# A change to a kernel

A Trainium2 kernel in Tile. Each change is traced through the code before it is run; then its result is given, and at the end why.

## The inputs

The reference program's inputs, by name, type and shape:

~~~text
L0_attn_inputs: float32 [16, 256, 128]
L0_attn_Wq: float32 [128, 32]
L0_attn_Wk: float32 [128, 32]
L0_attn_Wvdown: float32 [128, 32]
L0_attn_Wvup: float32 [32, 128]
L0_ffn_w_gate: int32 [384, 128]
L0_ffn_w_up: int32 [384, 128]
L0_ffn_w_down: int32 [128, 384]
L1_attn_Wq: float32 [4, 128, 128]
L1_attn_Wk: float32 [4, 128, 128]
L1_attn_Wv: float32 [4, 128, 128]
L1_attn_Wo: float32 [4, 128, 128]
L1_attn_bo: float32 [4, 128]
L1_attn_ln1_g: float32 [4, 128]
L1_attn_ln1_b: float32 [4, 128]
L1_attn_W1: float32 [4, 128, 512]
L1_attn_b1: float32 [4, 512]
L1_attn_W2: float32 [4, 512, 128]
L1_attn_b2: float32 [4, 128]
L1_attn_ln2_g: float32 [4, 128]
L1_attn_ln2_b: float32 [4, 128]
L1_ffn_phi: float32 [128, 64, 32]
L1_ffn_W: float32 [64, 128, 128]
L1_ffn_b: float32 [64, 128]
L2_attn_Wq: float32 [128, 128]
L2_attn_Wk: float32 [128, 128]
L2_attn_Wv: float32 [128, 128]
L2_attn_Wo: float32 [128, 128]
L2_ffn_w1: float32 [128, 512]
L2_ffn_b1: float32 [512]
L2_ffn_w2: float32 [512, 128]
L2_ffn_b2: float32 [128]
L3_attn_in_proj_w: float32 [128, 512]
L3_attn_conv_w: float32 [256, 4]
L3_attn_conv_b: float32 [256]
L3_attn_B_proj_w: float32 [128, 1024]
L3_attn_C_proj_w: float32 [128, 1024]
L3_attn_dt_bias: float32 [16]
L3_attn_A_log: float32 [16]
L3_attn_D_param: float32 [16]
L3_attn_out_proj_w: float32 [256, 128]
L3_attn_resid_mix_m: float32 [2, 128]
L3_attn_mamba_scale: float32 [128]
L3_attn_m_fc_w: float32 [128, 512]
L3_attn_m_proj_w: float32 [512, 128]
L3_attn_m_mlp_scale: float32 [128]
L3_attn_resid_mix_a: float32 [2, 128]
L3_attn_q_w: float32 [128, 128]
L3_attn_k_w: float32 [128, 32]
L3_attn_v_w: float32 [128, 32]
L3_attn_o_w: float32 [128, 128]
L3_attn_q_gain: float32 [16]
L3_attn_attn_scale: float32 [128]
L3_attn_a_fc_w: float32 [128, 512]
L3_attn_a_proj_w: float32 [512, 128]
L3_attn_a_mlp_scale: float32 [128]
L3_ffn_gate_w: float32 [128, 8]
L3_ffn_w1: float32 [8, 128, 512]
L3_ffn_w2: float32 [8, 512, 128]
~~~

## The kernel

This version passes the check below. Parts that the changes do not touch are left out, as marked.

~~~python
import math
from contextlib import ExitStack, contextmanager
import numpy as np
import concourse.bass as bass
import concourse.tile as tile
from concourse import mybir
from concourse._compat import with_exitstack
F32 = mybir.dt.float32
I32 = mybir.dt.int32
BF16 = mybir.dt.bfloat16
AF = mybir.ActivationFunctionType
ALU = mybir.AluOpType
AX = mybir.AxisListType
PSUM = bass.MemoryType.PSUM
NB, SEQ, P, D = 16, 256, 128, 128
NG, NT, GT = 8, 4, 512
BANKS = {"mm": 2, "s": 2, "o": 2, "t": 2}
MAMBA_BANKS = {"s": 6, "o": 2, "mm": "s", "t": "s"}
LAST_BANKS = {"s": 5, "sum": 2, "xin": 1, "mm": "s", "t": "s"}
ONE_RING = {"s": 8, "mm": "s", "t": "s"}
RING_BANKS = {"s": 7, "o": 1, "mm": "s", "t": "s"}
NEG = -(2.0**100)
SCAN_HEADS = [8 * c + 2 * j + u for c in range(2) for u in range(2) for j in range(4)]
LN_EPS = 1e-5
RMS_EPS = float(np.finfo(np.float32).eps)
class Pack:
    def __init__(self):
        self.parts, self.at, self.n = [], {}, 0
    def add(self, name, a):
        a = np.asarray(a)
        a = a.reshape(a.shape[0], -1)
        self.at[name] = (self.n, a.shape[1])
        self.n += a.shape[1]
        self.parts.append(a)
    def array(self):
        return np.ascontiguousarray(np.concatenate(self.parts, axis=1))
def rows_to_partitions(w):
    w = np.asarray(w)
    return w.reshape(-1, P, w.shape[1]).transpose(1, 0, 2)
def heads_padded(w):
    out = np.zeros((D, 4, 32), w.dtype)
    out[:, :, :16] = w.reshape(D, 4, 16)
    return out.reshape(D, 128)
def constants():
# ... lines 45 to 52 left out
    c.add("iota", np.tile((p % 64).astype(f), (P, 1)))
# ... lines 54 to 62 left out
    for name, fn in (("cos", np.cos), ("sin", np.sin)):
        c.add(name, np.tile(fn(ang).astype(f).reshape(2, P, 4).transpose(1, 0, 2), (1, 2, 1)))
    return c
def attention_constants():
    p = np.arange(P) % 32
    c = Pack()
    c.add("sel", ((p[:, None] < 12) & (p[:, None] % 4 == np.arange(4)[None, :])).astype(np.float32))
    c.add("rows", np.tile((p[:, None] < 12).astype(np.float32), (1, P)))
    return c
# ... lines 72 to 141 left out
def idle(n):
    for _ in range(n):
        yield
def bc(ap, axis, n):
    ap = ap.unsqueeze(axis)
    shape = list(ap.shape)
    shape[axis] = n
    return ap.to_broadcast(shape)
class Ctx:
    def __init__(self, tc, const, work, psum):
        self.tc, self.nc = tc, tc.nc
        self.c, self.work, self.psum = const, work, psum
        self.turn = 0
        self.banks = {}
        self.cb = {}
    def t(self, shape, tag, bufs=None, pool=None, dt=F32):
        return (pool or self.work).tile(list(shape), dt, tag=tag, name=tag, bufs=bufs)
    def ps(self, tag):
        if isinstance(self.banks[tag], str):
            tag = self.banks[tag]
        return self.psum.tile([P, 512], F32, tag=tag, name="ps_" + tag, bufs=self.banks[tag])
    def interleave(self, steps, depth, lead, order=1):
        steps, active = list(steps), []
        leads = [lead] * len(steps) if isinstance(lead, int) else list(lead)
        while steps or active:
            if steps and len(active) < depth and (not active or active[-1][1] >= active[-1][2]):
                active.append([steps.pop(0), 0, leads.pop(0)])
            for a in active[::order]:
                a[1] += 1
                if next(a[0], self) is self:
                    active.remove(a)
    def copy(self, out, in_):
        self.turn += 1
        if self.turn % 2:
            self.nc.vector.tensor_copy(out, in_)
        else:
            self.nc.scalar.copy(out, in_)
    def rsqrt(self, out, in_, scale, eps):
        n = int(np.prod(in_.shape[1:]))
        g = self.nc.gpsimd
        g.tensor_scalar(out, in_, scale, eps, ALU.mult, ALU.add)
        g.tensor_tensor(out, out, self.mhalf[:, :n], ALU.pow)
    def stats(self, src, kept=""):
        v = self.nc.vector
        bufs = 1 if kept else 6
        st = self.t([P, NT, 6], "ln_st", 3)
        mv = self.t([P, NT, 2], "ln_mv" + kept, bufs)
        for k in range(NT):
            v.bn_stats(out=st[:, k, :], in_=src[:, k, :])
        for k in range(NT):
            v.bn_aggr(out=mv[:, k, :], in_=st[:, k, :])
        rs = self.t([P, NT], "ln_rs" + kept, bufs)
        self.rsqrt(rs, mv[:, :, 1], 1.0, LN_EPS)
        return mv, rs
    def normed(self, out, src, mv, rs):
        for k in range(NT):
            self.nc.vector.tensor_scalar(
                out[:, k, :], src[:, k, :], mv[:, k, 0:1], rs[:, k : k + 1], ALU.subtract, ALU.mult
            )
    def stats_nb(self, src, kept=None):
        mv, rs = self.stats(src)
        g = self.nc.gpsimd
        nb, to = kept or (self.t([P, NT], "ln_nb", 6), rs)
        g.tensor_scalar(nb, mv[:, :, 0], -1.0, None, ALU.mult)
        g.tensor_tensor(nb, nb, rs, ALU.mult)
        if kept:
            g.tensor_copy(to, rs)
        return nb, to
    def normed_act(self, out, src, nb, rs):
        for t in range(NT):
            self.nc.scalar.activation(
                out[:, t, :], src[:, t, :], AF.Identity, bias=nb[:, t : t + 1], scale=rs[:, t : t + 1]
            )
    def norm_to(self, out, src, wait=1):
        mv, rs = self.stats(src)
        for _ in range(wait):
            yield
        self.normed(out, src, mv, rs)
    def norm(self, src, tag, bufs=2, wait=1):
        out = self.t([P, NT, D], tag, bufs)
        yield from self.norm_to(out, src, wait)
        return out
    def residual(self, x, y, wait=1):
        n = yield from self.norm(y, "ln_y", 2, wait)
        self.nc.gpsimd.tensor_tensor(x, x, n, ALU.add)
    def rmsnorm(self, src, tag, bufs=2, wait=0):
# ... lines 228 to 232 left out
        rs = self.t([P, NT], "rms_rs", 3)
# ... lines 234 to 239 left out
    def transposed_ps(self, src, cols=slice(0, D)):
        out = self.ps("t")
        n = cols.stop - cols.start
        for k in range(NT):
            self.nc.tensor.transpose(out[:n, k * P : (k + 1) * P], src[:, k, cols], self.c["ident"])
        return out
    def transposed(self, src, tag, bufs=2, cols=slice(0, D)):
        n = cols.stop - cols.start
        ps = self.transposed_ps(src, cols)
        out = self.t([n, GT], tag, bufs)
        self.copy(out, ps[:n, :])
        return out
    def mm(self, out, lhsT, rhs, start=True, stop=True):
        self.nc.tensor.matmul(out, lhsT=lhsT, rhs=rhs, start=start, stop=stop, skip_group_check=True)
    def tokens_ps(self, xT, w):
        out = self.ps("mm").rearrange("p (t d) -> p t d", t=NT)
        xs = [xT] if len(xT.shape) == 2 else [xT[:, k, :] for k in range(xT.shape[1])]
        ws = [w] if len(w.shape) == 2 else [w[:, k, :] for k in range(w.shape[1])]
        for k in range(NT):
            for j, (a, b) in enumerate(zip(xs, ws, strict=True)):
                self.mm(out[:, k, :], a[:, k * P : (k + 1) * P], b, j == 0, j == len(xs) - 1)
        return out
    def tokens(self, xT, w, tag, bufs=2):
        ps = self.tokens_ps(xT, w)
        out = self.t([P, NT, D], tag, bufs)
        self.copy(out, ps)
        return out
    def attention_pools(self):
# ... lines 268 to 279 left out
        with self.tc.tile_pool(name="att", bufs=1) as pool:
# ... lines 281 to 284 left out
    def variants(self, src, tag):
        nc, mask = self.nc, self.c["head8"]
        out = self.t([P, 4, GT], tag, 2)
        for v in (0, 1):
            nc.scalar.activation(out[:, v, :], src, AF.Copy, scale=mask[:, v : v + 1])
        nc.gpsimd.tensor_tensor(out[:, 2:4, :], bc(src, 1, 2), bc(mask[:, 2:4], 2, GT), ALU.mult)
        return out
    def values_put(self, g, v, src):
        to = self.vm[g % 2][:, :, v, :].rearrange("p t (r n) -> p t r n", r=4)
        lo = 16 * (v % 2)
        self.nc.scalar.copy(to[:, :, :, lo : lo + 8], src)
    def turns(self, items):
        now = 0
        items = [[start, 0, steps] for start, steps in items]
        while items:
            for item in items[:]:
                for _ in range(min(3, now - item[0] + 1 - item[1])):
                    item[1] += 1
                    if next(item[2], self) is self:
                        items.remove(item)
                        break
            now += 1
    def attention_stage(self, head, early, first, tail, beside=iter(())):
        got = [{} for _ in range(NG)]
        heads = [head(g, got[g]) for g in range(NG)]
        for _ in range(first):
            next(heads[0])
        self.attention_pools()
        for _ in heads[0]:
            pass
        def batch(g, b):
            yield from self.attention(g, b, got[g])
            if b == 1:
                yield from tail(g, got[g]["yT"])
        items = [(12 * g + 6 * b, batch(g, b)) for g in range(NG) for b in range(2)]
        items = items[::-1] + [(12 * g - early, heads[g]) for g in range(1, NG)] + [(9, beside)]
        with self.tc.manual_schedule():
            self.turns(items)
# ... lines 323 to 417 left out
    def blocks_transposed(self, e, n, tag):
        tp = self.ps("t")
        for j in range(n):
            self.nc.tensor.transpose(tp[:, j * P : (j + 1) * P], e[:, j * P : (j + 1) * P], self.c["ident"])
        out = self.t([P, 512], tag, 3)
        self.nc.vector.tensor_copy(out[:, : n * P], tp[:, : n * P])
        return out
    def mlp_hidden(self, xT, w1, func, b1=None, bufs=2):
        out = self.t([P, 4, GT], "mlp_h", bufs)
        for f in range(4):
            ps = self.ps("s")
            self.mm(ps, w1[:, f * P : (f + 1) * P], xT)
            bias = 0.0 if b1 is None else b1[:, f : f + 1]
            self.nc.scalar.activation(out[:, f, :], ps, func, bias=bias)
        return out
# ... lines 433 to 456 left out
    def by_feature(src, tag):
        ps = k.transposed_ps(src)
        out = k.t([P, GT], tag, 2)
        nc.scalar.copy(out, ps)
        return out
    def scores(qk, b):
        s = k.ps("s")
        k.mm(s, ident, negs, True, False)
        for t in range(2):
            q = qk[0][:, (2 * b + t) * P : (2 * b + t + 1) * P]
            k.mm(s[:, t * SEQ : (t + 1) * SEQ], q, qk[1][:, b * SEQ : (b + 1) * SEQ], False, t == 1)
        return s
# ... lines 469 to 481 left out
    def weights(sc, nm):
        e = k.t([P, 512], "e", 4)
        sm = k.t([P, 2], "sm", 6)
        for t in range(2):
            sl = slice(t * SEQ, (t + 1) * SEQ)
            nc.scalar.activation(
                e[:, sl], sc[:, sl], AF.Exp, bias=nm[:, t : t + 1], scale=-scale, accum_out=sm[:, t : t + 1]
            )
        return e, sm
    def weights_T(e):
        tp = k.ps("s")
        for j in range(4):
            nc.tensor.transpose(tp[:, j * P : (j + 1) * P], e[:, j * P : (j + 1) * P], k.c["ident"])
        eT = k.t([P, 512], "eT", 3)
        nc.scalar.copy(eT, tp)
        return eT
    def product(eT, val, b):
        ps = k.ps("s")
        for t in range(2):
            for kb in range(2):
                at = (2 * t + kb) * P
                k.mm(ps[:, t * D : (t + 1) * D], eT[:, at : at + P], val[:, 2 * b + kb, :], kb == 0, kb == 1)
        return ps
    def divided(o, ps, sm, b):
        v.reciprocal(sm, sm)
        to = o[:, 2 * b : 2 * b + 2, :]
        v.tensor_tensor(to, ps[:, : 2 * D].rearrange("p (t d) -> p t d", t=2), bc(sm, 2, D), ALU.mult)
    def group(g):
        nb, rs = k.stats_nb(x[g])
# ... lines 511 to 546 left out
        mv, rs = k.stats(o)
# ... lines 548 to 551 left out
        nb, rs = k.stats_nb(x[g])
# ... lines 553 to 583 left out
        mv, rs = k.stats(y)
# ... lines 585 to 588 left out
        nb, rs = k.stats_nb(x[g])
# ... lines 590 to 603 left out
def rest_of_l0(k, x, z, y):
    yield from k.residual(x, y)
    yield
    nb, rs = k.stats_nb(x)
    yield
    k.normed_act(z, x, nb, rs)
# ... lines 610 to 624 left out
    def ffn(i, g):
        late = i == 3 and g in k.over
        yield from l1_ffn(k, z[g], ws[i], rows[f"b2{i}"], xn[g] if late else z[g])
        if i == 3 and not late:
            yield
            yield from k.residual(x[g], z[g])
            yield
            yield from then(g)
# ... lines 633 to 637 left out
    def beside(a, b):
        for _ in a:
            next(b, k)
            yield
    steps[0] = beside(steps[0], rest_of_l0(k, x[NG - 1], z[NG - 1], y7))
    k.interleave(steps, 5, leads, -1)
def l1_norm_T(k, z, g, b):
    xn = yield from k.norm(z, "xn")
    ps = k.transposed_ps(xn)
    out = k.t([P, GT], "xT", 2)
    k.nc.scalar.activation(out, ps, AF.Identity, bias=b, scale=g)
    return out
def l1_ffn(k, z, w, b2, out):
    hT = yield from l1_norm_T(k, z, w["ln2_g"], w["ln2_b"])
    k.nc.gpsimd.tensor_tensor(z, z, bc(b2, 1, NT), ALU.add)
# ... lines 653 to 663 left out
def l1_mix(k, z, w, bo, n, hT=None):
# ... lines 665 to 668 left out
    tiles = lambda b: [slice((2 * b + t) * P, (2 * b + t + 1) * P) for t in range(2)]
# ... lines 670 to 700 left out
    for b in range(2):
# ... lines 702 to 707 left out
        for h, s in enumerate(ss):
            s = s[:, : 3 * P].rearrange("p (j n) -> p j n", j=3)
            k.mm(s[:, 0:3:2, :], ident, bc(negmask, 1, 2), False, True)
            v.tensor_reduce(mx[:, b, :, h, 16], s, AX.X, ALU.max, negate=True)
        v.tensor_tensor(mx[:, b, 1, :, 16], mx[:, b, 1, :, 16], mx[:, b, 2, :, 16], ALU.min)
        if b == 0:
            nc.scalar.activation(q, q, AF.Exp)
            v.scalar_tensor_tensor(ke, ke, 1.0, kr, ALU.min, ALU.add)
        yield
    q2T = k.t([P, GT], "q2T", 2)
# ... lines 718 to 729 left out
    cps = k.ps("mm")[:, : 3 * 65].rearrange("p (u n) -> p u n", u=3)
    first = slice(0, 64)
    for u, t, rows, start, stop in (
        (0, 0, first, True, True), (1, 0, slice(0, P), True, True), (2, 0, slice(0, P), True, False), (2, 1, first, False, True)
    ):
        for b, r in enumerate(halves):
            k.mm(cps[r, u, :], ke[rows, 2 * b + t, :], lin[rows, 2 * b + t, :], start, stop)
    den = k.t([P, 3], "den", 2)
    v.tensor_scalar(den, cps[:, :, 64], 1e-6, None, ALU.add)
    v.reciprocal(den, den)
    at = ctx[:, 1:4, 0:64]
# ... lines 741 to 744 left out
    for b in range(2):
# ... lines 746 to 751 left out
        e = k.t([P, 4, 3, P], "e", 3)
        for h, s in enumerate(ss):
            nc.scalar.activation(e[:, h].rearrange("p j n -> p (j n)"), s[:, : 3 * P], AF.Exp)
        for j in (0, 2):
            nc.gpsimd.affine_select(
                e[:, :, j, :], e[:, :, j, :], [[0, 4], [1, P]], ALU.is_ge, 0.0, base=0, channel_multiplier=-1
            )
        es.append(e)
        yield
    o = k.ps("o")
    for b, e in enumerate(es):
        (_, q1), both = tiles(b), slice(2 * b * P, (2 * b + 2) * P)
        for h, r in enumerate(heads):
            k.mm(o[r, both], val[:, 2 * b, h, :], e[:, h, 0:2, :], b == 0, False)
        for h, r in enumerate(heads):
            k.mm(o[r, q1], val[:, 2 * b + 1, h, :], e[:, h, 2, :], False, b == 1)
    oT = k.t([P, GT], "oT", 1)
# ... lines 769 to 775 left out
    rec = k.t([P, 2, NT, 4], "rec", 2)
    for b, ol in enumerate(ols):
        ts = slice(2 * b, 2 * b + 2)
        v.reciprocal(rec[:, 1, ts], ol[:, :, 64:68])
# ... lines 780 to 800 left out
def soft_inputs(k, x, pool):
    xs = k.dram.tile([P, NG, NT, D], F32, tag="xs", name="xs")
    xn = [pool.tile([P, NT, D], F32, tag=f"mxn{g}", name=f"mxn{g}") for g in range(NG)]
    def fill(g):
        k.nc.sync.dma_start(out=xs[:, g], in_=x[g])
        nb, rs = k.stats_nb(x[g])
        yield
        k.normed_act(xn[g], x[g], nb, rs)
    return xs, xn, fill
def soft_end(k, x, xs, rt, back):
    v, gp = k.nc.vector, k.nc.gpsimd
    k.nc.sync.dma_start(out=back, in_=xs)
    st = k.t([P, NT, 6], "ln_st", 3)
    mv = k.t([P, NT, 2], "ln_mv", 6)
    for t in range(NT):
        v.bn_stats(out=st[:, t, :], in_=x[:, t, :])
    for t in range(NT):
        v.bn_aggr(out=mv[:, t, :], in_=st[:, t, :])
    rs = k.t([P, NT], "ln_rs", 6)
    gp.tensor_tensor(rs, mv[:, :, 1], rt, ALU.mult)
    gp.tensor_tensor(rs, rs, rt, ALU.mult)
    k.rsqrt(rs, rs, 1.0, LN_EPS)
    gp.tensor_tensor(rs, rs, rt, ALU.mult)
    yield from idle(2)
    k.normed(x, x, mv, rs)
    gp.tensor_tensor(x, back, x, ALU.add)
def stage_soft_moe(k, x, w, wdram, bdram, xn, xs, fill):
    nc, v = k.nc, k.nc.vector
    ident = k.c["ident"]
    phi = w["phi"]
# ... lines 831 to 843 left out
    def biases():
        left = k.t([P, 16 * D], "mdisp", 3)
        nc.gpsimd.memset(left, 0.0)
        for i in range(3):
            nc.sync.dma_start(out=left[32 * i : 32 * i + 4, :], in_=bdram)
        nc.gpsimd.tensor_copy(bias, left)
        for i in (1, 2):
            for at in (slice(32, 64), slice(64, P))[i - 1 :]:
                nc.gpsimd.tensor_tensor(left[at, :], left[at, :], bias[at, :], ALU.subtract)
                nc.gpsimd.tensor_copy(bias[at, :], left[at, :])
    def late(g):
        y = k.t([P, NT, D], "slT", 3)
        yield from k.norm_to(y, xn[g])
        nc.gpsimd.tensor_tensor(x[g], x[g], y, ALU.add)
        yield
        yield from fill(g)
    def logits(n):
        lg = lgs[n % 2]
        part = k.t([P, 2, NB], "mpart", 2)
        for b in range(NB):
# ... lines 864 to 869 left out
            nc.scalar.copy(lg[:, :, b, :], ps)
            v.tensor_reduce(part[:, :, b], ps, AX.X, ALU.max)
            yield
        new = k.t([P, 2, NB], "mtop", 4)
        v.tensor_tensor(new, top[-1], part, ALU.max)
        f = fade[n] = k.t([P, 2, NB], "mfade", 3)
        v.tensor_tensor(f, top[-1], new, ALU.subtract)
# ... lines 877 to 880 left out
    def slots(n):
        lg = lgs[n % 2]
        disp, rest = {}, []
        def maxima(c, t):
            src = lg[:, t, :, c * P : (c + 1) * P]
            e = disp[c, t] = k.t([P, NB, P], "mdisp", 3)
            m = k.t([P, P], "mm", 1)
            v.tensor_tensor(e[:, 0:8, :], src[:, 0:8, :], src[:, 8:16, :], ALU.max)
            v.tensor_tensor(e[:, 0:4, :], e[:, 0:4, :], e[:, 4:8, :], ALU.max)
            v.tensor_tensor(e[:, 0:2, :], e[:, 0:2, :], e[:, 2:4, :], ALU.max)
            v.tensor_tensor(m, e[:, 0, :], e[:, 1, :], ALU.max)
            v.tensor_tensor(e, src, bc(m, 1, NB), ALU.subtract)
            nc.scalar.activation(e, e, AF.Exp)
        def weights(c, t):
            e = disp[c, t]
            s = k.t([P, 4, P], "msum", 1)
            v.tensor_tensor(s, e[:, 0:4, :], e[:, 4:8, :], ALU.add)
            for i in (8, 12):
                v.tensor_tensor(s, s, e[:, i : i + 4, :], ALU.add)
            for i in (2, 1):
                v.tensor_tensor(s[:, 0:i, :], s[:, 0:i, :], s[:, i : 2 * i, :], ALU.add)
            r = k.t([P, P], "mrec", 1)
            v.reciprocal(r, s[:, 0, :])
            v.tensor_tensor(e, e, bc(r, 1, NB), ALU.mult)
        def inputs(c, half):
            out = k.t([P, 8, P], "slT", 3)
            for q in range(2):
                ps = k.ps("mm").rearrange("p (b n) -> p b n", b=4)
                for i in range(4):
                    b = 8 * half + 4 * q + i
                    for t in range(2):
                        g, at = tile_of(b, t)
                        k.mm(ps[:, i, :], xn[g][:, at, :], disp[c, t][:, b, :], t == 0, t == 1)
                nc.scalar.copy(out[:, 4 * q : 4 * q + 4, :], ps)
            return out
        def experts(c, half, slT):
            pss = [k.ps("mm") for _ in range(2)]
            at = (2 * n + c) * D
            for ps in pss:
                k.mm(ps, quarter, bc(bias[:, at : at + D], 1, 4), True, False)
            for q, ps in enumerate(pss):
                for i in range(4):
                    for e in range(4):
# ... lines 924 to 971 left out
    def share(n):
        lg = lgs[n % 2]
        got = k.t([P, 2, NB], "mgot", 2)
        f = fade[n]
        for b in range(NB):
# ... lines 977 to 991 left out
            for t in range(2):
                g, at = tile_of(b, t)
                if n:
                    v.scalar_tensor_tensor(x[g][:, at, :], x[g][:, at, :], f[:, t, b : b + 1], ps[:, t, 0:D], ALU.mult, ALU.add)
                else:
                    v.tensor_copy(x[g][:, at, :], ps[:, t, 0:D])
            nc.scalar.copy(got[:, :, b], ps[:, :, D])
# ... lines 999 to 1006 left out
    def end(g, f, got):
# ... lines 1008 to 1010 left out
        v.tensor_tensor(r, r, got[:, :, bs], ALU.add)
        rt = k.over[g] if g in k.over else k.t([P, NT], "mendt", 3)
        v.reciprocal(rt.rearrange("p (b t) -> p t b", b=2), r)
        if g in k.over:
# ... lines 1015 to 1020 left out
    for n in range(-2, blocks):
        parts = [
            share(n) if n >= 0 else None,
            logits(n + 2) if n + 2 < blocks else None,
            slots(n + 1) if 0 <= n + 1 < blocks else None,
        ]
        if n == -2:
# ... lines 1028 to 1031 left out
        while parts:
            done = [p for p in parts[:] if next(p, k) is k]
            parts = [p for p in parts if p not in done]
def stage_l2_attn(k, x, w, xs, decays):
    nc, v = k.nc, k.nc.vector
    def beside():
        for g, rt in k.over.items():
            yield from soft_end(k, x[g], xs[:, g], rt, k.t([P, NT, D], "back", 1))
            yield
        yield from decays
    def head(g, got):
        yield
        if g == 0:
            xn = k.t([P, NT, D], "xn", 1)
            k.normed_act(xn, x[g], *k.kept)
            yield from idle(3)
        else:
            xn = yield from k.norm(x[g], "xn", 1, 2)
            yield
        ps = k.transposed_ps(xn)
        xT = k.t([P, GT], "xT", 2)
        nc.scalar.copy(xT, ps)
        yield from idle(2)
        ps = k.ps("mm")
        k.mm(ps, w["wk"], xT)
        got["kT"] = k.t([P, GT], "kT", 3)
        nc.scalar.copy(got["kT"], ps)
        yield
        ps = k.ps("mm")
        k.mm(ps, w["wq"], xT)
        got["qT"] = k.t([P, GT], "qT", 2)
        v.tensor_scalar(got["qT"], ps, 8.0**-0.5, None, ALU.mult)
        yield
        got["km"] = k.variants(got["kT"], "km")
        yield from idle(6)
        got["qm"] = k.variants(got["qT"], "qm")
        yield from idle(2)
        ps = k.tokens_ps(xT, w["wv"]).rearrange("p t (r v d) -> p t r v d", r=4, v=4)
        for n in range(4):
            k.values_put(g, n, ps[:, :, :, n, :])
        yield
    def tail(g, yT):
        yield
        ps = k.tokens_ps(yT, w["wo"])
        y = k.t([P, NT, D], "y", 2)
        nc.scalar.copy(y, ps)
        yield
        yield from k.residual(x[g], y, 2)
    k.attention_stage(head, 10, 4, tail, beside())
def l2_ffn(k, x, w, b2):
    v = k.nc.vector
    mv, rs = k.stats(x)
    yield
    xn = k.t([P, NT, D], "n", 3)
    k.normed(xn, x, mv, rs)
    yield
    ps = k.transposed_ps(xn)
    xT = k.t([P, GT], "nT", 3)
    k.nc.scalar.copy(xT, ps)
    yield
    h = k.t([P, 4, GT], "mlp_h", 1)
    for n in range(4):
        ps = k.ps("s")
        k.mm(ps, w["w1"][:, n * P : (n + 1) * P], xT)
        k.nc.scalar.activation(h[:, n, :], ps, AF.Gelu, bias=w["b1"][:, n : n + 1])
        if n % 2:
            yield
    ps = k.tokens_ps(h, w["w2"].rearrange("p (c n) -> p c n", c=4))
    yield
    y = k.t([P, NT, D], "y", 2)
    v.tensor_tensor(y, ps, bc(b2, 1, NT), ALU.add)
    yield
    mv, rs = k.stats(y)
    yield from idle(2)
    k.normed(y, y, mv, rs)
    k.nc.gpsimd.tensor_tensor(x, x, y, ALU.add)
    yield
def l3_decays(k, rows, lm, pool):
    nc, v = k.nc, k.nc.vector
    e = k.t([P, 16], "sp_e", 1, pool)
    nc.scalar.activation(e, rows["dt_bias"], AF.Abs)
# ... lines 1113 to 1126 left out
    dt = k.t([P, 16], "dt", 1, pool)
    v.scalar_tensor_tensor(dt, rows["dt_bias"], 0.0, acc, ALU.max, ALU.add)
    a = k.t([P, 16], "sp_a", 1, pool)
    nc.scalar.activation(a, rows["A_log"], AF.Exp)
    v.scalar_tensor_tensor(a, a, -1.0, dt, ALU.mult, ALU.mult)
    yield
    for h in range(16):
        nc.scalar.activation(lm[:, h, :], k.c["diff"], AF.Exp, scale=a[:, h : h + 1])
        yield from idle(3)
        for at in (0, SEQ):
# ... lines 1137 to 1139 left out
        yield
def l3_values(k, g, xm, w, got):
    nc, v = k.nc, k.nc.vector
    xv = k.scan_val[g % 2]
    sq = k.t([P, NT, D], "rms_sq", 2)
    nc.gpsimd.tensor_tensor(sq, xm, xm, ALU.mult)
    yield
    ss = k.t([P, NT], "rms_ss", 3)
    v.tensor_reduce(ss, sq, AX.X, ALU.add)
    rs = k.t([P, NT], "rms_rs", 3)
    k.rsqrt(rs, ss, 1.0 / D, RMS_EPS)
    yield
    n = k.t([P, NT, D], "n", 3)
    v.tensor_tensor(n, xm, bc(rs, 2, D), ALU.mult)
    ps = k.transposed_ps(xm)
    got["xmT"] = k.t([P, GT], "xmT", 2)
    nc.scalar.copy(got["xmT"], ps)
    yield
    ps = k.transposed_ps(n)
    nT = k.t([P, GT], "nT", 3)
    nc.scalar.copy(nT, ps)
    yield
    win = w["in"]
    pads = []
    for c in range(2):
        ps = k.ps("mm")
        k.mm(ps, win[:, c * P : (c + 1) * P], nT)
        pad = k.t([P, 2, SEQ + 3], "pad", 2)
        nc.gpsimd.memset(pad[:, :, 0:3], 0.0)
        nc.scalar.copy(pad[:, :, 3:], ps.rearrange("p (b n) -> p b n", b=2))
        pads.append(pad)
    yield
    val = got["val"] = k.t([P, 2, GT], "val", 2)
    gate = got["gate"] = k.t([P, 2, GT], "gate", 2)
    for c, pad in enumerate(pads):
        tap = lambda j, c=c: w["convw"][:, 4 * c + j : 4 * c + j + 1]
        acc = val[:, c, :]
        acc2 = acc.rearrange("p (b n) -> p b n", b=2)
        v.tensor_scalar(acc2, pad[:, :, 3:], tap(3), w["convb"][:, c : c + 1], ALU.mult, ALU.add)
        for j in range(3):
            v.scalar_tensor_tensor(acc2, pad[:, :, j : j + SEQ], tap(j), acc2, ALU.mult, ALU.add)
        yield
        nc.scalar.activation(acc, acc, AF.Silu)
        ps = k.ps("mm")
        k.mm(ps, win[:, (2 + c) * P : (3 + c) * P], nT)
        nc.scalar.activation(gate[:, c, :], ps, AF.Silu)
        yield
        ps = k.ps("t")
        for t in range(NT):
            nc.tensor.transpose(ps[:, t * P : (t + 1) * P], val[:, c, t * P : (t + 1) * P], k.c["ident"])
        src = ps.rearrange("p (t i u d) -> p t i u d", t=NT, i=4, u=2)
        for u in range(2):
            nc.scalar.copy(xv[:, :, 8 * c + u : 8 * c + 8 : 2, 16 * u : 16 * u + 16], src[:, :, :, u, :])
    yield
def l3_scan(k, g, xm, w, lm, got):
    nc, v = k.nc, k.nc.vector
    xv = k.scan_val[g % 2]
    pairs = []
    def project(j):
        out = []
        for name in "BC":
            ps = k.ps("mm")
            k.mm(ps, w[name][:, j * P : (j + 1) * P], got["xmT"])
            s = k.t([P, GT], name + "T", 4)
            nc.scalar.copy(s, ps)
            out.append(s)
        pairs.append(out)
    for j in range(2):
        project(j)
        yield
    val, gate = got["val"], got["gate"]
    ms, y = [], None
    for t in range(10):
        if t < 8:
            n, new = SEQ * (t % 2), []
            for i in range(2):
                B, C = pairs[2 * (t // 2) + i]
                ss = [k.ps("s") for _ in range(2)]
                for hh, s in enumerate(ss):
                    r = slice(64 * hh, 64 * hh + 64)
                    k.mm(s[:, 0:SEQ], B[r, n : n + P], C[r, n : n + SEQ], True, False)
                for hh, s in enumerate(ss):
                    r = slice(64 * hh, 64 * hh + 64)
                    k.mm(s[:, SEQ : SEQ + P], B[r, n + P : n + SEQ], C[r, n + P : n + SEQ], False, True)
                for hh, s in enumerate(ss):
                    m = k.t([P, SEQ + P], "scan", 10)
                    v.tensor_tensor(m, s[:, : SEQ + P], lm[:, SCAN_HEADS[4 * (t // 2) + 2 * i + hh], :], ALU.mult)
                    new.append(m)
        if t in (5, 9):
            yc = val[:, t // 8, :]
            v.scalar_tensor_tensor(yc, yc, w["D"][:, t // 8 : t // 8 + 1], y, ALU.mult, ALU.add)
            nc.gpsimd.tensor_tensor(yc, yc, gate[:, t // 8, :], ALU.mult)
        if 0 < t < 9:
            if t in (1, 5):
                y = k.ps("o")
            last, n = t - 1, SEQ * ((t - 1) % 2)
            for kb in range(2):
                to = slice(n + kb * P, n + SEQ)
                for j, m in enumerate(ms):
                    k.mm(
                        y[32 * j : 32 * j + 32, to],
                        xv[:, 2 * (last % 2) + kb, SCAN_HEADS[4 * (last // 2) + j], :],
                        m[:, kb * SEQ : (kb + 2) * P],
                        last % 4 == 0 and kb == 0,
                        last % 4 == 3 and kb == 1,
                    )
        if t < 6:
            project(t + 2)
        ms = new
        yield
    ps = k.tokens_ps(val, w["out"].rearrange("p (c n) -> p c n", c=2))
    yield
    v.tensor_tensor(xm, ps, xm, ALU.add)
    yield
def scaled(k, w, row):
    w = w.rearrange("p (c n) -> p c n", n=D)
    k.nc.vector.tensor_tensor(w, w, bc(row, 1, w.shape[1]), ALU.mult)
def l3_mid_mlp(k, x, fc, proj):
    nc, v = k.nc, k.nc.vector
    sq = k.t([P, NT, D], "rms_sq", 2)
    nc.gpsimd.tensor_tensor(sq, x, x, ALU.mult)
    yield
    ss = k.t([P, NT], "rms_ss", 3)
    v.tensor_reduce(ss, sq, AX.X, ALU.add)
    rs = k.t([P, NT], "rms_rs", 3)
    k.rsqrt(rs, ss, 1.0 / D, RMS_EPS)
    yield from idle(2)
    n = k.t([P, NT, D], "n", 3)
    v.tensor_tensor(n, x, bc(rs, 2, D), ALU.mult)
    yield
    ps = k.transposed_ps(n)
    nT = k.t([P, GT], "nT", 3)
    nc.scalar.copy(nT, ps)
    yield
    h = k.t([P, 4, GT], "mlp_h", 1)
    for i in range(4):
        ps = k.ps("s")
        k.mm(ps, fc[:, i * P : (i + 1) * P], nT)
        nc.scalar.activation(h[:, i, :], ps, AF.Relu)
        nc.scalar.activation(h[:, i, :], h[:, i, :], AF.Square)
        if i % 2:
            yield
    ps = k.tokens_ps(h, proj.rearrange("p (c n) -> p c n", c=4))
    yield
    v.tensor_tensor(x, ps, x, ALU.add)
    yield
def l3_rotated(k, xa, w, bufs=1, pool=None):
    nc, v = k.nc, k.nc.vector
    sq = k.t([P, NT, D], "rms_sq", min(bufs, 2))
    nc.gpsimd.tensor_tensor(sq, xa, xa, ALU.mult)
    yield from idle(3)
    ss = k.t([P, NT], "rms_ss", 3)
    v.tensor_reduce(ss, sq, AX.X, ALU.add)
    rs = k.t([P, NT], "rms_rs", 3)
    k.rsqrt(rs, ss, 1.0 / D, RMS_EPS)
    yield from idle(2)
    n = k.t([P, NT, D], "n", bufs)
    v.tensor_tensor(n, xa, bc(rs, 2, D), ALU.mult)
    yield
    ps = k.transposed_ps(n)
    nT = k.t([P, GT], "nT", bufs)
    nc.scalar.copy(nT, ps)
    yield from idle(2)
    qkv = k.t([P, NT, 288], *(("gate", 2) if pool else ("qkv", 1)))
    for t in range(NT):
        ps = k.ps("mm")
        k.mm(ps[:, :288], nT[:, t * P : (t + 1) * P], w["qkv"])
        nc.scalar.copy(qkv[:, t, :], ps[:, :288])
        if t % 2:
            yield
    qk = qkv[:, :, 0:256].rearrange("p t (h d) -> p t h d", d=8)
    sq = k.t([P, NT, 256], *(("val", 2) if pool else ("sq", 1)))
    tmp = sq.rearrange("p t (h d) -> p t h d", d=8)
    nc.gpsimd.tensor_tensor(tmp, qk, qk, ALU.mult)
    vs = k.t([P, NT, 32], "vs", 1 if pool else 2, pool)
    nc.gpsimd.tensor_copy(vs, qkv[:, :, 256:288])
    yield from idle(3)
    ss = k.t([P, NT * 32], "ss", 2)
    v.tensor_reduce(ss, sq.rearrange("p t (h d) -> p (t h) d", d=8), AX.X, ALU.add)
    v.tensor_scalar(ss, ss, 1.0 / 8, RMS_EPS, ALU.mult, ALU.add)
    yield
    nc.scalar.activation(ss, ss, AF.Sqrt)
    yield
    v.reciprocal(ss, ss)
    yield from idle(2)
    v.tensor_tensor(qk, qk, bc(ss.rearrange("p (t h) -> p t h", t=NT), 3, 8), ALU.mult)
    yield
    x1, x2 = qk[:, :, :, 0:4], qk[:, :, :, 4:8]
    trig = {n: bc(k.c[n].rearrange("p (t d) -> p t d", t=NT), 2, 32) for n in ("cos", "sin")}
    rot = k.t([P, NT, 256], "rot", 1, pool)
    r4 = rot.rearrange("p t (h d) -> p t h d", d=8)
    nc.gpsimd.tensor_tensor(r4[:, :, :, 0:4], x1, trig["cos"], ALU.mult)
    nc.gpsimd.tensor_tensor(r4[:, :, :, 4:8], x2, trig["cos"], ALU.mult)
    yield
    v.tensor_tensor(tmp[:, :, :, 0:4], x2, trig["sin"], ALU.mult)
    v.tensor_tensor(tmp[:, :, :, 4:8], x1, trig["sin"], ALU.mult)
    yield from idle(2)
    v.tensor_tensor(r4[:, :, :, 0:4], r4[:, :, :, 0:4], tmp[:, :, :, 0:4], ALU.add)
    v.tensor_tensor(r4[:, :, :, 4:8], r4[:, :, :, 4:8], tmp[:, :, :, 4:8], ALU.subtract)
    return rot, vs
def l3_gqa(k, xa, w, gain, first):
    nc, v = k.nc, k.nc.vector
    def head(g, got):
        if g == 0:
            yield
            rot, vs = first
        else:
            rot, vs = yield from l3_rotated(k, xa[g], w)
        yield
        ps = k.transposed_ps(rot, slice(P, 2 * P))
        got["kT"] = k.t([P, GT], "kT", 3)
        nc.scalar.copy(got["kT"], ps)
        yield
        got["qT"] = k.t([P, GT], "qT", 2)
        v.tensor_scalar(got["qT"], k.transposed_ps(rot, slice(0, P)), gain, 1.0 / math.sqrt(8.0), ALU.mult, ALU.mult)
        yield
        got["km"] = k.variants(got["kT"], "km")
        yield from idle(6)
        for t in range(NT):
            src = vs[:, t, :].rearrange("p (r d) -> p r d", r=4)
            to = k.vm[g % 2][:, t].rearrange("p v (r n) -> p v r n", r=4)
            for u in range(2):
                nc.scalar.copy(to[:, u::2, :, 16 * u : 16 * u + 8], bc(src, 1, 2))
        yield from idle(2)
        got["qm"] = k.variants(got["qT"], "qm")
        yield
    def tail(g, yT):
        yield
        ps = k.tokens_ps(yT, w["o"])
        y = k.t([P, NT, D], "y", 2)
        nc.scalar.copy(y, ps)
        yield
        nc.gpsimd.tensor_tensor(xa[g], xa[g], y, ALU.add)
        yield
    k.attention_stage(head, 26, 1, tail)
def stage_trunk(k, x, l2, b2, w, rows, lm, xm, first, pool):
    nc, v = k.nc, k.nc.vector
    mix_m, mix_a = rows["resid_mix_m"], rows["resid_mix_a"]
    msum = k.t([P, D], "msum", 1)
    k.scan_val = [k.t([P, NT, 16, 32], f"scan_val{i}", 1) for i in range(2)]
    got = [{} for _ in range(NG)]
    def before(g):
        yield from l2_ffn(k, x[g], l2, b2)
        if g == 0:
            nc.gpsimd.tensor_tensor(msum, mix_m[:, 0:D], mix_m[:, D : 2 * D], ALU.add)
        got[g]["norm"] = k.stats(x[g], f"_{g}")
        yield from idle(3)
        n0 = k.t([P, NT, D], "y", 2)
        k.normed(n0, x[g], *got[g]["norm"])
        nc.gpsimd.tensor_tensor(xm[g], n0, bc(msum, 1, NT), ALU.mult)
        if g < 2:
            nc.gpsimd.memset(k.scan_val[g], 0.0)
        if g == 0:
            scaled(k, w["out"], rows["mamba_scale"])
            scaled(k, w["mproj"], rows["m_mlp_scale"])
            scaled(k, w["o"], rows["attn_scale"])
            scaled(k, w["aproj"], rows["a_mlp_scale"])
        yield
        yield from l3_values(k, g, xm[g], w, got[g])
    def behind(g):
        yield from l3_mid_mlp(k, xm[g], w["mfc"], w["mproj"])
        n0 = k.t([P, NT, D], "y", 2)
        k.normed(n0, x[g], *got[g]["norm"])
        nc.gpsimd.tensor_tensor(n0, n0, bc(mix_a[:, D : 2 * D], 1, NT), ALU.mult)
        yield from idle(2)
        v.tensor_tensor(xm[g], xm[g], bc(mix_a[:, 0:D], 1, NT), ALU.mult)
        nc.gpsimd.tensor_tensor(xm[g], xm[g], n0, ALU.add)
        yield
    def rotate():
        first.extend((yield from l3_rotated(k, xm[0], w, 3, pool)))
    at = [23 + 8 * g for g in range(NG)]
    items = [(at[g] - 2, l3_scan(k, g, xm[g], w, lm, got[g])) for g in range(NG)]
    items += [(at[g] + 12, behind(g)) for g in range(NG)]
    items += [(at[g] - 23, before(g)) for g in range(NG)][::-1]
    with k.tc.manual_schedule():
        k.turns(items + [(at[-1] - 5, rotate())])
def stage_last(k, x, xm, w, xn, probs, out):
    nc, v = k.nc, k.nc.vector
    ident, ones = k.c["ident"], k.c["ones"]
    ne, cap, nb = 8, 64, 4
    iota = k.c["iota"].rearrange("p (e c) -> p e c", e=2)
    slots, sums = {}, {}
    def normed(out, src, mv, rs):
        nb = k.t([P, NT], "ln_nb", 3)
        nc.gpsimd.tensor_scalar(nb, mv[:, :, 0], -1.0, None, ALU.mult)
        nc.gpsimd.tensor_tensor(nb, nb, rs, ALU.mult)
        yield from idle(2)
        for t in range(NT):
            nc.scalar.activation(
                out[:, t, :], src[:, t, :], AF.Identity, bias=nb[:, t : t + 1], scale=rs[:, t : t + 1]
            )
    def last(g):
        xg = xm[g]
        sq = k.t([P, NT, D], "rms_sq", 2)
        nc.gpsimd.tensor_tensor(sq, xg, xg, ALU.mult)
        yield
        ss = k.t([P, NT], "rms_ss", 3)
        v.tensor_reduce(ss, sq, AX.X, ALU.add)
        rs = k.t([P, NT], "rms_rs", 3)
        k.rsqrt(rs, ss, 1.0 / D, RMS_EPS)
        yield from idle(2)
# ... lines 1441 to 1459 left out
        v.tensor_tensor(y, y, xg, ALU.add)
        mv, rs = k.stats(y)
        yield from idle(2)
        k.normed(y, y, mv, rs)
        nc.gpsimd.tensor_tensor(x[g], x[g], y, ALU.add)
        yield
        mv, rs = k.stats(x[g])
        yield from normed(xn[g], x[g], mv, rs)
        yield
        ps = k.transposed_ps(xn[g])
# ... lines 1470 to 1478 left out
        m = k.t([P, NT], "pm", 3)
        v.tensor_reduce(m, p, AX.X, ALU.max)
        v.tensor_tensor(p, p, bc(m, 2, ne), ALU.subtract)
        nc.scalar.activation(p, p, AF.Exp)
# ... lines 1483 to 1489 left out
    def selection(q):
# ... lines 1491 to 1497 left out
        for n in range(cap // 8):
            best = k.t([rows, 8], "best", 2)
            v.max(out=best, in_=cur)
            nxt = k.t([rows, SEQ], "top", 2)
            v.match_replace(out=nxt, in_to_replace=best, in_values=cur, imm_value=-1.0)
# ... lines 1503 to 1514 left out
        rank = k.ps("s")[:, : 2 * rows].rearrange("p (t r) -> p t r", t=2)
        k.mm(rank[:, 0, :], k.c["before"], mk[:, 0, :])
        k.mm(rank[:, 1, :], ones, mk[:, 0, :], True, False)
        k.mm(rank[:, 1, :], k.c["before"], mk[:, 1, :], False, True)
        slot = slots[q] = k.t([P, 2, rows], "slot", 3)
        v.scalar_tensor_tensor(slot, rank, 1.0, mk, ALU.add, ALU.mult)
        v.tensor_scalar(slot, slot, -1.0, None, ALU.add)
        yield
    def pair_of(q, pair):
        def one_hot(i):
            b, r = nb * q + i, i * ne + 2 * pair
            hot = k.t([P, 2, P], "hot", 6)
            by_expert = hot.rearrange("p t (e c) -> p t e c", e=2)
            v.tensor_tensor(by_expert, bc(iota, 1, 2), bc(slots[q][:, :, r : r + 2], 3, cap), ALU.is_equal)
            back = k.t([P, 2, P], "back", 6)
            at = b * ne + 2 * pair
            nc.gpsimd.tensor_tensor(
                back.rearrange("p t (e c) -> p t e c", e=2), by_expert, bc(probs[:, :, at : at + 2], 3, cap), ALU.mult
            )
            return hot, back
# ... lines 1535 to 1577 left out
        if pair == 0:
            sums[q] = [k.ps("sum").rearrange("p (t d) -> p t d", t=NT) for _ in range(2)]
        for u, o in enumerate(sums[q]):
            for n in range(NT):
                i, t = 2 * u + n // 2, n % 2
# ... lines 1583 to 1589 left out
        yield
        got = [k.stats(ob) for ob in obs]
        yield from idle(2)
        for u, ob in enumerate(obs):
            g = 2 * q + u
            n = k.t([P, NT, D], "ln_y", 3)
            k.normed(n, ob, *got[u])
            nc.gpsimd.tensor_tensor(x[g], x[g], n, ALU.add)
            nc.sync.dma_start(out=out[2 * g : 2 * g + 2].rearrange("b (t p) d -> p (b t) d", p=P), in_=x[g])
        yield
    items = []
    for q in range(4):
        items += [(25 + 8 * q + 2 * pair, pair_of(q, pair)) for pair in range(4)]
    items = items[::-1] + [((19, 25, 33, 42)[q], selection(q)) for q in range(4)]
    items += [((0, 1, 3, 5, 7, 9, 19, 21)[g], last(g)) for g in range(NG)]
    with k.tc.manual_schedule():
        k.turns(items)
@with_exitstack
def program(ctx: ExitStack, tc: tile.TileContext, xin, dram, at, out):
    nc = tc.nc
    pool = lambda name, side="left", **kw: tc.tile_pool(name=name, bufs=1, side=side, **kw)
    weights = {}
    def opened(name, side):
        weights[name] = pool(name, side)
        return weights[name].__enter__()
    def closed(name):
        weights[name].__exit__(None, None, None)
    def load(p, name, only=None, dt=F32):
        got = {}
        for n, (a, width) in at[name].items():
            if only is not None and n not in only:
                continue
            src = dram[name][:, a : a + width]
            t = p.tile([src.shape[0], width], dt, tag=f"{name}_{n}", name=f"{name}_{n}")
            nc.sync.dma_start(out=t, in_=src)
            got[n] = t
        return got
    def load_rows(p, name):
        n = dram[name].shape[1]
        t = p.tile([P, n], F32, tag=name, name=name)
        nc.sync.dma_start(out=t, in_=dram[name].to_broadcast([P, n]))
        return {x: t[:, a : a + w] for x, (a, w) in at[name].items()}
    base = ctx.enter_context(pool("base"))
    p0 = opened("w0", "right")
    x = [base.tile([P, NT, D], F32, tag=f"x{g}", name=f"x{g}") for g in range(NG)]
    for g in range(NG):
        nc.sync.dma_start(out=x[g], in_=xin[2 * g : 2 * g + 2].rearrange("b (t p) d -> p (b t) d", p=P))
        if g == 0:
            const = load(base, "const", {"ident"})
            l0, l0v = load(p0, "l0"), load(p0, "l0v")
            const.update(load(base, "const", {"negmask"}))
        elif g == 2:
            l0f = load(p0, "l0f", dt=I32)
    const.update(load(base, "const", set(at["const"]) - {"ident", "negmask"}))
    k = Ctx(tc, const, None, None)
    k.load = load
    k.mhalf = base.tile([P, P], F32, tag="mhalf", name="mhalf")
    nc.gpsimd.memset(k.mhalf, -0.5)
    k.over = {g: base.tile([P, NT], F32, tag=f"over{g}", name=f"over{g}") for g in (NG - 2, NG - 1)}
    k.kept = [base.tile([P, NT], F32, tag=f"kept{n}", name=f"kept{n}") for n in range(2)]
    rows1 = load_rows(base, "l1rows")
    @contextmanager
    def phase(name, banks=BANKS, side="left"):
        with pool("work_" + name, side) as k.work, tc.tile_pool(name="psum_" + name, bufs=1, space=PSUM) as k.psum:
            k.banks = banks
            yield
    def stage(name, side, fn, *args, banks=BANKS):
        with phase(name, banks, side):
            fn(k, x, *args)
    pa = opened("wa", "left")
    l1 = [load(pa, f"l1_{i}") for i in range(4)]
    k.dram = ctx.enter_context(tc.tile_pool(name="spill", bufs=1, space=bass.MemoryType.DRAM))
    pz = opened("z", "left")
    z = [pz.tile([P, NT, D], F32, tag=f"z{g}", name=f"z{g}") for g in range(NG)]
    hand = [pz.tile(shape, F32, tag=f"hand_{n}", name=f"hand_{n}") for n, shape in (("y", [P, NT, D]), ("xT", [P, GT]))]
    stage("l0", "left", stage_l0, l0, l0v, l0f, z, l1[0], *hand, banks=ONE_RING)
    closed("w0")
    l2 = load(opened("wb", "right"), "l2")
    psoft = opened("soft", "right")
    l1f = load(psoft, "l1f")
    xs, xn, fill = soft_inputs(k, x, psoft)
    stage("l1a", "left", stage_l1_attn, l1, rows1, z, fill, xn, *hand, banks=RING_BANKS)
    closed("z")
    closed("wa")
    stage("l1f", "left", stage_soft_moe, l1f, dram["l1fw"], dram["l1fb"], xn, xs, fill)
    closed("soft")
    pe = opened("we", "right")
    last = load(pe, "l3", {"afc", "aproj"})
    pc = opened("wc", "right")
    l3 = load(pc, "l3", set(at["l3"]) - set(last))
    l3.update(last)
    rows3 = load_rows(pc, "l3rows")
    pl = opened("lm", "right")
    lm = pl.tile([P, 16, SEQ + P], F32, tag="lm", name="lm")
    stage("l2a", "left", stage_l2_attn, l2, xs, l3_decays(k, rows3, lm, pl), banks=RING_BANKS)
    pm = opened("xm", "left")
    xm = [pm.tile([P, NT, D], F32, tag=f"xm_{g}", name=f"xm_{g}") for g in range(NG)]
    with pool("first", "left") as pf:
        first = []
        stage("l3m", "left", stage_trunk, l2, rows1["l2b2"], l3, rows3, lm, xm, first, pf, banks=MAMBA_BANKS)
        closed("lm")
        with phase("l3g", RING_BANKS):
            l3_gqa(k, xm, l3, l3["gain"], first)
    closed("wc")
    pd = opened("wd", "right")
    last.update(load(pd, "moe"))
    en = [pd.tile([P, NT, D], F32, tag=f"exn{g}", name=f"exn{g}") for g in range(NG)]
    probs = pd.tile([P, 2, NB * 8], F32, tag="probs", name="probs")
    stage("last", "left", stage_last, xm, last, en, probs, out, banks=LAST_BANKS)
    closed("wd")
    closed("we")
    closed("wb")
    closed("xm")
def kernel(**inputs):
    import concourse.bacc as bacc
    from concourse.bass_utils import run_bass_kernel_spmd
    inputs = {n: np.asarray(a) for n, a in inputs.items()}
    packed = packs(inputs)
    nc = bacc.Bacc("TRN2", target_bir_lowering=False, num_devices=1)
    arrays = {"in_x": np.ascontiguousarray(inputs["L0_attn_inputs"])}
    arrays.update({f"in_{n}": p.array() for n, p in packed.items()})
    aps = {
        n: nc.dram_tensor(n, a.shape, mybir.dt.from_np(a.dtype), kind="ExternalInput").ap() for n, a in arrays.items()
    }
    out = nc.dram_tensor("out_0", (NB, SEQ, D), F32, kind="ExternalOutput").ap()
    with tile.TileContext(nc) as tc:
        program(
            tc, aps["in_x"], {n: aps[f"in_{n}"] for n in packed}, {n: p.at for n, p in packed.items()}, out
        )
    r = run_bass_kernel_spmd(nc, [arrays], core_ids=[0])
    return r.results[0]["out_0"]
~~~

## The check

Each version is built for the chip and then run in the instruction-level simulator with its race detector on. The run must end, and the outputs must be finite and agree with the reference within bounds. A version can fail by a data race, a semaphore race, a deadlock, NaN or inf, wrong values, a read of memory that it has not written, or a refusal by the build. The simulator fills memory that was never written with NaN and refuses most reads of bytes that still belong to an earlier tile. Tile gives a tile its slot at its first write; tiles of one tag take their slots in the order in which the code first writes them, while other ready work may be reordered; a deadlock over slots is found when the kernel is built.

## Change 1, to the kernel above

~~~diff
--- before.py
+++ after.py
@@ -1077,11 +1077,18 @@
         nc.scalar.copy(y, ps)
         yield
         yield from k.residual(x[g], y, 2)
+        if g == 0:
+            yield from idle(2)
+            mv, rs = k.stats(x[g])
+            yield from idle(2)
+            nc.scalar.copy(k.kept2[0], mv)
+            nc.scalar.copy(k.kept2[1], rs)
     k.attention_stage(head, 10, 4, tail, beside())
-def l2_ffn(k, x, w, b2):
+def l2_ffn(k, x, w, b2, got=None):
     v = k.nc.vector
-    mv, rs = k.stats(x)
-    yield
+    mv, rs = got or k.stats(x)
+    if not got:
+        yield
     xn = k.t([P, NT, D], "n", 3)
     k.normed(xn, x, mv, rs)
     yield
@@ -1337,7 +1344,7 @@
     v.tensor_tensor(r4[:, :, :, 0:4], r4[:, :, :, 0:4], tmp[:, :, :, 0:4], ALU.add)
     v.tensor_tensor(r4[:, :, :, 4:8], r4[:, :, :, 4:8], tmp[:, :, :, 4:8], ALU.subtract)
     return rot, vs
-def l3_gqa(k, xa, w, gain, first):
+def l3_gqa(k, x, xa, w, gain, mix, first):
     nc, v = k.nc, k.nc.vector
     def head(g, got):
         if g == 0:
@@ -1371,7 +1378,16 @@
         yield
         nc.gpsimd.tensor_tensor(xa[g], xa[g], y, ALU.add)
         yield
-    k.attention_stage(head, 26, 1, tail)
+    k.attention_stage(head, 26, 5, tail, next_mix(k, x[NG - 1], xa[NG - 1], mix, k.kept2))
+def next_mix(k, x, xm, mix, norm):
+    nc = k.nc
+    n0 = k.t([P, NT, D], "y", 2)
+    k.normed(n0, x, *norm)
+    nc.gpsimd.tensor_tensor(n0, n0, bc(mix[:, D : 2 * D], 1, NT), ALU.mult)
+    yield from idle(2)
+    nc.vector.tensor_tensor(xm, xm, bc(mix[:, 0:D], 1, NT), ALU.mult)
+    nc.gpsimd.tensor_tensor(xm, xm, n0, ALU.add)
+    yield
 def stage_trunk(k, x, l2, b2, w, rows, lm, xm, first, pool):
     nc, v = k.nc, k.nc.vector
     mix_m, mix_a = rows["resid_mix_m"], rows["resid_mix_a"]
@@ -1379,7 +1395,8 @@
     k.scan_val = [k.t([P, NT, 16, 32], f"scan_val{i}", 1) for i in range(2)]
     got = [{} for _ in range(NG)]
     def before(g):
-        yield from l2_ffn(k, x[g], l2, b2)
+        yield from l2_ffn(k, x[g], l2, b2, k.kept2 if g == 0 else None)
+        yield from idle(at[g] - 23 - early[g])
         if g == 0:
             nc.gpsimd.tensor_tensor(msum, mix_m[:, 0:D], mix_m[:, D : 2 * D], ALU.add)
         got[g]["norm"] = k.stats(x[g], f"_{g}")
@@ -1398,19 +1415,18 @@
         yield from l3_values(k, g, xm[g], w, got[g])
     def behind(g):
         yield from l3_mid_mlp(k, xm[g], w["mfc"], w["mproj"])
-        n0 = k.t([P, NT, D], "y", 2)
-        k.normed(n0, x[g], *got[g]["norm"])
-        nc.gpsimd.tensor_tensor(n0, n0, bc(mix_a[:, D : 2 * D], 1, NT), ALU.mult)
-        yield from idle(2)
-        v.tensor_tensor(xm[g], xm[g], bc(mix_a[:, 0:D], 1, NT), ALU.mult)
-        nc.gpsimd.tensor_tensor(xm[g], xm[g], n0, ALU.add)
-        yield
+        if g == NG - 1:
+            nc.vector.tensor_copy(k.kept2[0], got[g]["norm"][0])
+            nc.vector.tensor_copy(k.kept2[1], got[g]["norm"][1])
+        else:
+            yield from next_mix(k, x[g], xm[g], mix_a, got[g]["norm"])
     def rotate():
         first.extend((yield from l3_rotated(k, xm[0], w, 3, pool)))
     at = [23 + 8 * g for g in range(NG)]
+    early = [4 * min(g, 2) + 8 * max(g - 2, 0) for g in range(NG)]
     items = [(at[g] - 2, l3_scan(k, g, xm[g], w, lm, got[g])) for g in range(NG)]
-    items += [(at[g] + 12, behind(g)) for g in range(NG)]
-    items += [(at[g] - 23, before(g)) for g in range(NG)][::-1]
+    items += [(at[g] + 12, behind(g)) for g in range(NG)][::-1]
+    items += [(early[g], before(g)) for g in range(NG)][::-1]
     with k.tc.manual_schedule():
         k.turns(items + [(at[-1] - 5, rotate())])
 def stage_last(k, x, xm, w, xn, probs, out):
@@ -1646,6 +1662,7 @@
     k.mhalf = base.tile([P, P], F32, tag="mhalf", name="mhalf")
     nc.gpsimd.memset(k.mhalf, -0.5)
     k.over = {g: base.tile([P, NT], F32, tag=f"over{g}", name=f"over{g}") for g in (NG - 2, NG - 1)}
+    k.kept2 = [base.tile(shape, F32, tag=f"kept2{n}", name=f"kept2{n}") for n, shape in enumerate(([P, NT, 2], [P, NT]))]
     k.kept = [base.tile([P, NT], F32, tag=f"kept{n}", name=f"kept{n}") for n in range(2)]
     rows1 = load_rows(base, "l1rows")
     @contextmanager
@@ -1689,7 +1706,7 @@
         stage("l3m", "left", stage_trunk, l2, rows1["l2b2"], l3, rows3, lm, xm, first, pf, banks=MAMBA_BANKS)
         closed("lm")
         with phase("l3g", RING_BANKS):
-            l3_gqa(k, xm, l3, l3["gain"], first)
+            l3_gqa(k, x, xm, l3, l3["gain"], rows3["resid_mix_a"], first)
     closed("wc")
     pd = opened("wd", "right")
     last.update(load(pd, "moe"))
~~~

### Trace

1. The hunks in order.
- `tail` (l2a): for g=0, after the residual, stats of `x[0]`, then two ACT copies into `k.kept2`.
- `l2_ffn`: optional `got`, with one yield fewer when it is given.
- `l3_gqa`: new arguments `x` and `mix`; `first` goes from 1 to 5; `next_mix` for group 7 becomes `beside`.
- `next_mix`: the old tail of `behind`, tag "y".
- `before`: uses `k.kept2` for g=0 and idles `at[g] - 23 - early[g]`.
- `behind`: g=7 only copies its norm to `kept2`; the others call `next_mix`.
- Items: `behind` is reversed and `before` starts at `early[g]`.
- `program`: two base tiles [128,4,2] and [128,4], and a changed call.

2. Does `kept2` hold the right data at its first read? In `tail(0)`, `k.residual(x[g], y, 2)` ends with the Pool add into `x[0]`. Two idles later `k.stats(x[g])` reads it, and after two more come `nc.scalar.copy(k.kept2[0], mv)` and `rs`. The shapes match: [P,NT,2] and [P,NT]. All operands are fp32 in SBUF, legal for ACT. Later in l2a `x[0]` would have to be changed by `soft_end`, but `k.over` has keys 6 and 7 only. The trunk's `got or k.stats(x)` sees a non-empty list, so `k.normed` uses statistics of the final `x[0]`. Each read follows its write in the code and is on tracked tiles.

3. Do the extra stats in l2a exhaust slots? "ln_mv" and "ln_rs" have 6 slots and "ln_st" has 3. The new pair lives two turns. Group heads are 12 turns apart, and `beside` and the residuals each hold a pair for only a few turns. `ln_st` is consumed within its own step. Six live at once cannot arise from the printed users. The left-out part of `attention` is not counted.

4. Trunk timing. `early` is 0, 4, 8, 16, 24, 32, 40, 48. The idle is 8g − early: 0, 4, 8, 8, and 8 up to g=7, never negative. `turns` gives one step per turn here. For g≥1, `l2_ffn` has steps 0 to 9, so the kept stats come at turn 8g+10, as before. For g=0 a yield is gone, so they come at turn 9 instead of 10.

5. Can the single "mlp_h" slot be asked for while another tile still has later accesses? In `l2_ffn` it is written at steps 3 and 4 and read by `tokens_ps` at step 5; for g=0 that is steps 2 to 4. Turns: g0 2–4, g1 7–9, g2 11–13, g3 19–21, g4 27–29, g5 35–37, g6 43–45, g7 51–53. `l3_mid_mlp` starts at 35+8g and uses it at steps 5 to 7: 40–42, 48–50, and on to 96–98. Modulo 8 the two occupy 3–5 and 0–2. Ranges are disjoint, so no wait cycle forms.

6. "y", two slots. `l2_ffn` holds it from step 6 to step 9: g0 5–8, g1 10–13, g2 14–17, g3 22–25, g7 54–57. `before`'s `n0` lives in one turn, 8g+13 (12 for g=0). `next_mix` holds it at 44+8g to 46+8g.
- Turn 12: g1's y plus `n0(0)` makes two.
- Turn 45: `next_mix(0)` plus `n0(4)` makes two, the latter finished in that turn.
- Turn 46: `l2_ffn(6)` asks for a slot; `n0(4)` is done, and `behind` items precede `before` items, so the last use of `next_mix(0)` is also earlier in the code.
This tag is tight, but never has a third live tile.

7. "n" and "nT", three slots. "n": `l2_ffn` early+1 to +2 (0–1 for g=0), `l3_values` 8g+16 to 17 (15–16 for g=0), mid MLP 38+8g to 39+8g. At most two meet. "nT": `l2_ffn` early+2 to +4, `l3_values` 8g+17 to 22 (both one turn earlier for g=0), mid 39+8g to 41+8g; also two at most. The rotation allocates "n" at turn 79, when the `l2_ffn` work is over.

8. Does the one-turn-earlier `l3_values(0)` disturb `scan`? `pad(0)` lives about 17–20, and group 1's pads come at 26. `val(0)` starts at 18 and is last read by the scan's `tokens_ps` at 33, while `val(2)` comes at 35. `xmT(0)` is last read at 28 and `xmT(2)` is written at 32. `scan_val[0]` is cleared at turn 12, before the transposes of group 0. `msum` is written at turn 12, before its read in the same step.

9. PSUM in the trunk: the six-bank ring holds across turns only the token products of `l2_ffn`, mid MLP and the scan, plus two banks inside a scan step. That is five at worst, and a further product within a step is read in that same step. Evacuation instructions stay after their products.

10. `kept2` rewritten: `behind(7)` starts at turn 91 and copies `got[7]["norm"]` after mid MLP, long after `l2_ffn(0)` read the old contents at turn 0. The tags "ln_mv_7" and "ln_rs_7" have one slot each and no other user, so the source still stands.

11. Does anything read `xm[7]` before it is mixed? The rotation in the trunk reads `xm[0]` only, whose `next_mix` ends at turn 46, before 74. In l3g `beside` runs at turns 9, 10 and 11. `heads[7]` starts at 12·7 − 26 = 58. Attention on group 7 and `tail(7)` come later still. `x[7]` is final after `l2_ffn(7)`, and `stage_last` changes it only afterwards. The arithmetic is that of the removed block, with the same operands.

12. Lifetimes: `rows3` lies in pool "wc", closed after the l3g phase; `x` and `kept2` lie in base. "y" in l3g has two slots and each tail holds one for two turns, with tails 12 turns apart, so `next_mix` at 9–11 can meet one tail at most. No tag of l3g is new.

13. `first=5`: the five calls run head 0 through `km`, stopping at the first of `idle(6)`. `k.vm` is touched only after that, by which time `attention_pools` has run. That function is partly left out; the printed uses before it need only `rot`, `kT`, `qT`, `gain`, `ident`, `head8`, PSUM banks of the ring and the work pool. l2a already allocates from the work pool before the same call.

14. Space: base grows by 32 + 16 bytes per partition, or 64 when each is padded to 32. The full total cannot be formed from the printed lines. Engine legality: the added Pool instructions touch SBUF only, so the ban that the Trainium skill's PSUM page states for GpSimd is kept.

15. Weighing. No fault was followed to a failure. The riskiest new access is the delayed read and write of `xm[7]` through `next_mix` with `kept2`; it closes by `(9, beside)` against the start of head 7 at turn 58. The one-slot "mlp_h" closes by the turn ranges of step 5. What remains is unseen space and `attention_pools`. A pass is forecast.

Verdict before the run: it passes the check (chance of passing: 87 in 100).

### Result

The version passed the check. It also gave the right result on a Trainium2 chip.

## Why change 1 passed

A near version deadlocked:

~~~text
DeadlockException: Deadlock detected!
Tile mlp_h_21874 (needed by I-21877, InstActivation from kernel.py::1285) is waiting for a slot of tag 'mlp_h' (without tag= or offset=, a tile's tag is its name) of pool 'work_l3m' (bufs=1); all of that tag's slots are held by mlp_h_21816.
Tile ps_s_21907 (needed by I-21909, InstMatmult from kernel.py::253) is waiting for a slot of tag 's' of pool 'psum_l3m' (bufs=6); all of that tag's slots are held by ps_s_21875, ps_s_21879, ps_s_21883, ps_s_21886, ps_s_21891, ps_s_21898.
If the tiles on a line above must be live at the same time, raise bufs= for their tag or give some of them another tag.
  line 1732, in kernel: with tile.TileContext(nc) as tc:
~~~

From that version to this one:

~~~diff
--- before.py
+++ after.py
@@ -1424,5 +1424,5 @@
         first.extend((yield from l3_rotated(k, xm[0], w, 3, pool)))
     at = [23 + 8 * g for g in range(NG)]
-    early = [min(4 * g, 12) + 8 * max(g - 3, 0) for g in range(NG)]
+    early = [4 * min(g, 2) + 8 * max(g - 2, 0) for g in range(NG)]
     items = [(at[g] - 2, l3_scan(k, g, xm[g], w, lm, got[g])) for g in range(NG)]
     items += [(at[g] + 12, behind(g)) for g in range(NG)][::-1]
~~~

It could most easily have broken at `h = k.t([P, 4, GT], "mlp_h", 1)`, a one-slot tag shared by `l2_ffn` and `l3_mid_mlp`. The passing line `early = [4 * min(g, 2) + 8 * max(g - 2, 0) for g in range(NG)]` gives 0, 4, 8, 16, 24, 32, 40, 48. `l2_ffn` uses the tile at `early` + 3 to + 5 for g≥1, so group 6 has turns 43–45 and group 7 has 51–53. `behind(g)` starts at 35+8g and uses its tile at 40+8g to 42+8g. The ranges never meet.

The near line gives 0, 4, 8, 12, 20, 28, 36, 44. Group 6 then uses the tile at 39–41. At turn 40 `behind(0)`, listed before the `before` items, asks for a second tile while group 6 still owes its other writes and reads. That fits `mlp_h_21874` waiting on `mlp_h_21816`. `ps_s_21875` likely waits for an activation into the new tile; the ring fills; `ps_s_21907`, numbered two before its matmul, likely belongs to a pair `ss` in `l3_scan`. The message does not name the groups.

The rule is that one tag's tiles take slots in code order, and under `tc.manual_schedule` each engine also issues its instructions in code order, so a holder whose last access comes later in the code can block for ever.

The trace in hindsight. Step 5 decided it: it counted both users' turns for "mlp_h" and found them disjoint, and the near version breaks exactly that. Step 9 is loose: "five at worst" should be three. The token products span 45 to 46, 42 to 43 and 33 to 34 and their repeats every 8 turns, except that `l2_ffn` has 4 to 5 for group 0 and 9 to 10 for group 1; at most one is carried over a turn, plus two banks inside a scan step. Step 8 misdates `msum`: it is written at turn 9, in the step of the kept stats before `idle(3)`, and read at turn 12, which is still in order. In step 5, "Modulo 8 the two occupy 3–5 and 0–2" holds for `l2_ffn` only from group 2 on; groups 0 and 1, at 2–4 and 7–9, are over long before turn 40. The other recounted turns agree, including 91, 58 and 79. Steps 3, 12 and 13 partly rested on the left-out `attention` and `attention_pools`, and step 14 could not form the space total; the pass settles these for the build and the simulator, and the chip run gave the right result.

To carry over. When a change shifts the start turns of interleaved generators that share a one-slot tag, list for each generator the turns from first write to last read, and check that no two ranges overlap, with the item order within a turn counted.
